# A change to a kernel

A Trainium2 kernel in raw Bass. Each change is traced through the code before it is run; then its result is given, and at the end why.

## The inputs

From the reference program:

~~~python
kernel_name = 'mk_prb_d1_jaxref_r4_6a2564'
_drawn_inputs = setup_inputs
def setup_inputs(seed: int=0):
    np.random.seed(seed)
    _w = jnp.asarray
    def _L0_attn_setup():
        import jax, jax.numpy as jnp
        import numpy as np
        B, T, D = (2, 512, 256)
        H, W = (16, 64)
        HD = D // H
        key = jax.random.key(seed)
        ks = jax.random.split(key, 5)
        s = 0.02
        return {'x': jax.random.normal(ks[0], (B, T, D), dtype=jnp.float32), 'Wqkv': jax.random.normal(ks[1], (3 * D, D), dtype=jnp.float32) * s, 'bqkv': jax.random.normal(ks[2], (3 * D,), dtype=jnp.float32) * s, 'Wo': jax.random.normal(ks[3], (D, D), dtype=jnp.float32) * s, 'bo': jax.random.normal(ks[4], (D,), dtype=jnp.float32) * s}
    _L0_attn_in = _L0_attn_setup()
    def _L0_ffn_setup():
        import jax, jax.numpy as jnp
        import numpy as np
        DIM = 256
        HIDDEN = 768
        SCALE = 1.0 / 127.0
        def _dequant(w_int, dtype):
            return w_int.astype(dtype) * jnp.asarray(SCALE, dtype)
        key = jax.random.key(seed)
        k_x, k_g, k_u, k_d = jax.random.split(key, 4)
        x = jax.random.normal(k_x, (4, 512, DIM), dtype=jnp.float32)
        w_gate = jax.random.randint(k_g, (HIDDEN, DIM), -127, 128, dtype=jnp.int32)
        w_up = jax.random.randint(k_u, (HIDDEN, DIM), -127, 128, dtype=jnp.int32)
        w_down = jax.random.randint(k_d, (DIM, HIDDEN), -127, 128, dtype=jnp.int32)
        return {'x': x, 'w_gate': w_gate, 'w_up': w_up, 'w_down': w_down}
    _L0_ffn_in = _L0_ffn_setup()
    _d = {'L0_attn_x': _L0_attn_in['x'], 'L0_attn_Wqkv': _L0_attn_in['Wqkv'], 'L0_attn_bqkv': _L0_attn_in['bqkv'], 'L0_attn_Wo': _L0_attn_in['Wo'], 'L0_attn_bo': _L0_attn_in['bo'], 'L0_ffn_w_gate': _L0_ffn_in['w_gate'], 'L0_ffn_w_up': _L0_ffn_in['w_up'], 'L0_ffn_w_down': _L0_ffn_in['w_down']}
    _x0 = _d['L0_attn_x']
    _d['L0_attn_x'] = jax.random.normal(jax.random.fold_in(jax.random.key(seed), 1), (1, 4096, 256), dtype=_x0.dtype)
    del _x0
    return _d
def setup_inputs(seed=0):
    import zlib
    import numpy as np
    out = dict(_drawn_inputs(seed))
    spreads = {}
    factors = {'L0_attn_Wqkv': 64.0, 'L0_attn_bqkv': 64.0, 'L0_attn_Wo': 64.0, 'L0_attn_bo': 64.0}
    for name, (base, spread) in spreads.items():
        noise = np.random.default_rng([zlib.crc32(name.encode()), seed]).standard_normal(out[name].shape)
        drawn = base * np.exp(spread * noise) if base else spread * noise
        out[name] = jnp.asarray(drawn.astype(out[name].dtype))
    for name, factor in factors.items():
        out[name] = (out[name] * factor).astype(out[name].dtype)
    return out
~~~

## The kernel

This version passes the check below. Parts that the changes do not touch are left out, as marked.

~~~python
from contextlib import ExitStack
import numpy as np
import concourse.bass as bass
from concourse import mybir
ALU = mybir.AluOpType
ACT = mybir.ActivationFunctionType
AX = mybir.AxisListType
F32 = mybir.dt.float32
F32R = mybir.dt.float32r
BF16 = mybir.dt.bfloat16
I32 = mybir.dt.int32
P = 128
T, D, HID = 4096, 256, 768
H, HD, W = 16, 16, 64
CH = 256
NC = T // CH
TPC = CH // P
KT = D // P
HT = HID // P
NQ = 4
QH = H // NQ
ROWS = 6 * HD + 1
VALID = 6 * HD
SELR = W + 3 * H
NEG = -1.0e38
EPS = 1e-5
QSCALE = 1.0 / float(np.sqrt(HD))
WSCALE = 1.0 / 127.0
VW = HD + 1
PRODUCTS = ((0, 0), (0, 1), (0, 2), (1, 0), (1, 1), (2, 0))
WQKV, WO, WG = 0, KT * 6, KT * 6 + KT * 2
WU = WG + KT * HT
WD = WU + KT * HT
NBLK = WD + HT * 2
def head_of(g):
    return 8 * (g % 2) + g // 2
def window_mask():
    r, s = np.arange(W)[:, None], np.arange(2 * W)[None, :]
    outside = ((s < W) & (s <= r)) | ((s >= W) & (s - W > r))
    return np.where(outside, NEG, 0.0).astype(np.float32)
def shape_constants():
    bf = np.dtype("bfloat16")
    eye = np.eye(W, dtype=np.float32)
    mask = window_mask()
    sel = np.zeros((SELR, H, P), np.float32)
    sel[:W] = mask[:, None, :]
    for part in range(3):
        for g in range(H):
            sel[W + part * H + g, g, :] = 1.0
    krow = np.zeros((2, H, W + CH), np.float32)
    krow[0, :, 0:W] = NEG
    krow = krow.reshape(2, H * (W + CH))
    left = np.zeros((P, W), np.float32)
    left[np.arange(P), np.arange(P) % W] = 1.0
    return {
        "ident": np.eye(P, dtype=np.float32),
        "identb": np.eye(P, dtype=np.float32).astype(bf),
        "pair": np.concatenate([eye, eye], 1).astype(bf),
        "mask4": np.tile(mask[:, None, :], (1, QH, 1)).astype(bf),
        "sel": sel.astype(bf),
        "left": left.astype(bf),
        "qrow": np.ones((1, H * CH), bf),
        "krow": krow.astype(bf),
    }
def layer_program(nc, x, Wqkv, bqkv, Wo, bo, w_gate, w_up, w_down,
                  ident, identb, pair, mask4, sel, left, qrow, krow, out):
    x_c = x.rearrange("a (c j p) d -> (a c) p j d", p=P, j=TPC)
    out_c = out.rearrange("a (c j p) d -> (a c) p j d", p=P, j=TPC)
    bqk_rows = bqkv[0:2 * D].rearrange("(m p) -> m p", p=P)
    bv_row = bqkv[2 * D:3 * D].rearrange("(a n) -> a n", a=1)
    bo_row = bo.rearrange("(a n) -> a n", a=1)
    with ExitStack() as ctx:
        def sb(name, shape, dt):
            return ctx.enter_context(nc.sbuf_tensor(name, shape, dt))
        def sem(name):
            return ctx.enter_context(nc.semaphore(name))
        def bank(name, dt=F32, n=512):
            return ctx.enter_context(nc.psum_tensor(name, [P, n], dt))
        ps_s = [bank(f"ps_s{i}") for i in range(2)]
        ps_t = [bank(f"ps_t{i}") for i in range(2)]
        ps_y = [bank(f"ps_y{i}") for i in range(2)]
        ps_d = [bank(f"ps_d{i}") for i in range(2)]
        identity = sb("identity", [P, P], F32)
        identity_b = sb("identity_b", [P, P], BF16)
        pair_eye = sb("pair_eye", [W, P], BF16)
        mask_quad = sb("mask_quad", [W, QH * P], BF16)
        mask_sel = sb("mask_sel", [SELR, H, P], BF16)
        minus_half = sb("minus_half", [P, TPC], F32)
        eps = sb("eps", [P, TPC], F32)
        one = sb("one", [P, H], F32)
        minus_one = sb("minus_one", [P, H], F32)
        bqk_in = sb("bqk_in", [4, P], F32)
        bqk_rows_dh = sb("bqk_rows_dh", [4, P], F32)
# ... lines 94 to 101 left out
        raw_i = sb("raw_i", [P, 3, HT * D], I32)
        raw_f = raw_i[:].bitcast(F32)
        x_in = sb("x_in", [P, 2, TPC, D], F32)
        stats = sb("stats", [P, TPC, 6], F32)
# ... lines 106 to 110 left out
        xn = sb("xn", [P, TPC, D], F32)
        xT_hi = sb("xT_hi", [P, 2, KT, CH], F32R)
        xT_lo = sb("xT_lo", [P, 2, KT, CH], F32R)
        x_bo = sb("x_bo", [P, 2, TPC, D], F32)
        qk_f = sb("qk_f", [P, 2, 2 * CH], F32)
        q_parts = sb("q_parts", [P, 3, 2, CH], BF16)
        k_parts = sb("k_parts", [P, 3, 2, W + CH], BF16)
        parts = (q_parts[:], k_parts[:, :, :, W:W + CH])
        wide = lambda t: t.rearrange("p (m t) -> p m t", m=2)
        v_f = sb("v_f", [P, TPC * D], F32)
        v_win = sb("v_win", [P, 2, TPC, 2, 2, H, VW], BF16)
        q_aug = [sb(f"q_aug{i}", [ROWS, H // 2, 2, CH], BF16) for i in range(2)]
        k_aug = [sb(f"k_aug{i}", [ROWS, H // 2, 2, W + CH], BF16) for i in range(2)]
        row_max = sb("row_max", [P, 2, H], F32)
        neg_max = sb("neg_max", [P, H], F32)
        neg_max_rest = sb("neg_max_rest", [P, H], F32)
        max_cols = sb("max_cols", [P, SELR], BF16)
        max_rows = sb("max_rows", [SELR, 2, P], BF16)
        p_f = raw_f[:, 0, 0:1024].rearrange("p (b n) -> p b n", b=2)
        p_hi = sb("p_hi", [P, 2, 512], BF16)
        p_lo = sb("p_lo", [P, 2, 512], BF16)
        recip = sb("recip", [P, 2, QH * 2], F32)
        y = sb("y", [P, TPC, D], F32)
        tanh_g = sb("tanh_g", [P, 2, CH], F32)
        h_f = sb("h_f", [P, 2, CH], F32)
        h_hi = sb("h_hi", [P, 2, HT, CH], F32R)
        h_lo = sb("h_lo", [P, 2, HT, CH], F32R)
        yT_hi = sb("yT_hi", [P, KT * CH], F32R)
        yT_lo = sb("yT_lo", [P, KT * CH], F32R)
        out_rows = sb("out_rows", [P, 2, TPC * D], F32)
        rest_sum = sb("rest_sum", [P, 3], F32)
        rest_squares = raw_f[:, 1:3].rearrange("p a n -> p (a n)").bitcast(BF16)
        ones_col = sb("ones_col", [P, 1], F32)
        rest_total = sb("rest_total", [1, 1], F32)
        first_fills = [(one[:], 1.0), (minus_one[:], -1.0), (eps[:], EPS), (minus_half[:], -0.5), (ones_col[:], 1.0)]
        fills = [(v_win[W:P, 1, 1, :, 1, :, 0:HD], 0.0)]
        fills += [(v_win[:, b, j, part, :, :, HD:VW], (1.0, 0.0)[part]) for part in range(2) for b in range(2) for j in range(TPC)]
        fills += [(k_parts[:, :, :, 0:W], 0.0)]
        NSET = len(first_fills) + len(fills)
        s_ident = sem("s_ident")
        s_const = sem("s_const")
        s_raw = [sem(f"s_raw{i}") for i in range(5)]
        s_set = sem("s_set")
# ... lines 154 to 188 left out
        s_max = sem("s_max")
        s_nm = sem("s_nm")
# ... lines 191 to 196 left out
        s_pv = sem("s_pv")
        s_rec = sem("s_rec")
        s_y = sem("s_y")
        s_gu = sem("s_gu")
        s_tanh = sem("s_tanh")
        s_gt = sem("s_gt")
        s_hf = sem("s_hf")
        s_hhi = sem("s_hhi")
        s_hlo = sem("s_hlo")
        s_yT = sem("s_yT")
        s_yhi = sem("s_yhi")
        s_ylo = sem("s_ylo")
        s_out = sem("s_out")
        s_res = sem("s_res")
        s_done = [sem(f"s_done{i}") for i in range(2)]
        NCONST = 7
        QA, KA, VA = 16 * 6, 16 * 6, 16 * 3
        def wait(eng, s, count):
            if count > 0:
                eng.wait_ge(s, count)
        def sweep(step):
            for c in range(1, NC):
                step(c, c % 2)
        def is_last(c, n=1):
            return c >= NC - n
        def is_first(c):
            return c == 0
        def hidden_bank(m):
            return 0 if m in (1, 3) else 1
        def slot_ahead(c, b, k):
            n = k + NQ + 1
            tile = TPC * c + n // NQ
            j = n // NQ
            if tile >= TPC * NC:
                return None
            return tile, j % TPC, (b if j < TPC else 1 - b), n % NQ
        max_cols_T = ps_s[1][:].bitcast(BF16)[0:SELR, 0:P]
        def w_bank(n):
            return (ps_s[0], ps_s[1], ps_t[0])[n % 3]
        block = ctx.enter_context(nc.Block())
        @block.sync
        def _(sp):
            sp.dma_start(x_in[:, 0], x_c[0]).then_inc(s_xin[0], 16)
            sp.dma_start(identity[:], ident).then_inc(s_ident, 16)
            sp.dma_start(raw_qkv[:], Wqkv.rearrange("(o p) d -> p o d", p=P)).then_inc(s_raw[0], 16)
            sp.dma_start(x_in[:, 1], x_c[1]).then_inc(s_xin[1], 16)
            sp.dma_start(bqk_in[:], bqk_rows).then_inc(s_bqin, 16)
            sp.dma_start(bv[:], bv_row.partition_broadcast(P)).then_inc(s_const, 16)
            sp.dma_start(bo_rows[:], bo_row.partition_broadcast(P)).then_inc(s_const, 16)
            sp.dma_start(identity_b[:], identb).then_inc(s_const, 16)
            sp.dma_start(pair_eye[:], pair).then_inc(s_const, 16)
            sp.dma_start(mask_quad[:].rearrange("r (h s) -> r h s", h=QH), mask4).then_inc(s_const, 16)
            sp.dma_start(mask_sel[:], sel).then_inc(s_const, 16)
            sp.dma_start(max_cols[:, 0:W], left).then_inc(s_const, 16)
            for b in range(2):
                sp.dma_start(q_aug[b][VALID:ROWS].rearrange("r h m t -> r (h m t)"), qrow).then_inc(s_augset, 16)
                sp.dma_start(k_aug[b][VALID:ROWS].rearrange("r h m t -> r (h m t)"), krow[b:b + 1]).then_inc(s_augset, 16)
            sp.dma_start(raw_o[:], Wo.rearrange("(o p) d -> p o d", p=P)).then_inc(s_raw[1], 16)
            for n, w in enumerate((w_gate, w_up, w_down)):
# ... lines 256 to 267 left out
            def copy_q(b, slot, part):
                sp.dma_start(q_aug[b][slice(slot, VALID, len(PRODUCTS))].rearrange("r h m t -> r (h m t)"),
                             q_parts[:, part].rearrange("p m t -> p (m t)")).then_inc(s_qaug, 16)
            def copy_k(b, slot, part):
                sp.dma_start(k_aug[b][slice(slot, VALID, len(PRODUCTS))].rearrange("r h m t -> r (h m t)"),
                             k_parts[:, part].rearrange("p m t -> p (m t)")).then_inc(s_kaug, 16)
# ... lines 274 to 286 left out
            def step(c, b):
                c0, c1 = c, c + 1
                if not is_last(c, 2):
                    sp.wait_ge(s_xbo, c1)
                    sp.wait_ge(s_xn, c1)
                    sp.dma_start(x_in[:, b], x_c[c + 2]).then_inc(s_xin[b], 16)
                if not is_last(c):
                    lay_out_qk(c + 1, 1 - b)
                    lay_out_v(c + 1, 1 - b)
                if not is_first(c):
                    sp.wait_ge(s_res, c0)
                    sp.dma_start(out_c[c - 1], out_rows[:, 1 - b].rearrange("p (j d) -> p j d", j=TPC)) \
                        .then_inc(s_done[1 - b], 16)
# ... lines 300 to 309 left out
        def _(pe):
            def dense(dst, stat_hi, stat_lo, mov_hi, mov_lo, first, last):
                pairs = [(stat_hi, mov_hi), (stat_lo, mov_hi), (stat_hi, mov_lo)]
                pairs = [(a, m) for a, m in pairs if a is not None and m is not None]
                for n, (a, m) in enumerate(pairs):
                    mm = pe.matmul(dst, a, m, start=first and n == 0, stop=last and n == len(pairs) - 1,
                                   skip_group_check=True)
                return mm
            def weight_blocks():
                blocks = [(raw_qkv[:, o, k * P:(k + 1) * P], 0) for k in range(KT) for o in range(6)]
                blocks += [(raw_o[:, o, k * P:(k + 1) * P], 1) for k in range(KT) for o in range(2)]
                for n in range(2):
                    src = raw_f[:, n].rearrange("p (o d) -> p o d", o=HT)
                    blocks += [(src[:, o, k * P:(k + 1) * P], 2 + n) for k in range(KT) for o in range(HT)]
                src = raw_f[:, 2].rearrange("p (o d) -> p o d", o=2)
                blocks += [(src[:, o, k * P:(k + 1) * P], 4) for k in range(HT) for o in range(2)]
                return blocks
# ... lines 327 to 340 left out
            def transpose_x(c, bank=ps_d[1]):
                pe.wait_ge(s_xn, c + 1)
                for k in range(KT):
                    for j in range(TPC):
                        mm = pe.transpose(bank[:, k * CH + j * P:k * CH + (j + 1) * P],
                                          xn[:, j, k * P:(k + 1) * P], identity[:])
                mm.then_inc(s_xT, 1)
            def project(c, b, q_or_k, bank):
                for m in range(2):
                    for k in range(KT):
                        blk = WQKV + k * 6 + 2 * q_or_k + m
                        mm = dense(bank[:, m * CH:(m + 1) * CH], w_hi[:, blk], w_lo[:, blk],
                                   xT_hi[:, b, k], xT_lo[:, b, k], k == 0, k == KT - 1)
                mm.then_inc(s_proj, 1)
# ... lines 355 to 363 left out
            def transpose_y(c):
                pe.wait_ge(s_y, 4 * (c + 1))
                for k in range(KT):
                    for j in range(TPC):
                        mm = pe.transpose(ps_d[0][:, k * CH + j * P:k * CH + (j + 1) * P],
                                          y[:, j, k * P:(k + 1) * P], identity[:])
                mm.then_inc(s_yT, 1)
            def output(c, b, j, exact):
                dst = ps_d[0][:, j * D:(j + 1) * D]
                for k in range(KT):
                    tok = slice(k * CH + j * P, k * CH + (j + 1) * P)
                    blk = WO + k * 2
                    dense(dst, yT_hi[:, tok], yT_lo[:, tok],
                          w_hi[:, blk:blk + 2].rearrange("p a n -> p (a n)"),
                          w_lo[:, blk:blk + 2].rearrange("p a n -> p (a n)"), k == 0, False)
                for k in range(HT):
                    blk = WD + k * 2
                    tok = slice(j * P, (j + 1) * P)
                    mm = dense(dst, h_hi[:, b, k, tok], h_lo[:, b, k, tok],
                               w_hi[:, blk:blk + 2].rearrange("p a n -> p (a n)"),
                               None if exact else w_lo[:, blk:blk + 2].rearrange("p a n -> p (a n)"),
                               False, k == HT - 1)
                if j == TPC - 1:
                    mm.then_inc(s_out, 1)
            def gate_up(c, b, m, exact):
                for n, first in enumerate((WG, WU)):
                    for k in range(KT):
                        blk = first + k * HT + m
                        mm = dense(ps_d[hidden_bank(m)][:, n * CH:(n + 1) * CH], w_hi[:, blk],
                                   None if exact else w_lo[:, blk], xT_hi[:, b, k], xT_lo[:, b, k],
                                   k == 0, k == KT - 1)
                mm.then_inc(s_gu, 1)
            def scores_by_query(t, j, b, u):
                n = NQ * t + u
                wait(pe, s_max, n - 1)
                pe.matmul(ps_s[u % 2][:], pair_eye[:], mask_quad[:], start=True, stop=False, skip_group_check=True)
                for i in range(QH):
                    g = QH * u + i
                    for half in range(2):
                        tok = j * P + half * W
                        mm = pe.matmul(ps_s[u % 2][half * W:(half + 1) * W, i * P:(i + 1) * P],
                                       q_aug[b][0:ROWS, g // 2, g % 2, tok:tok + W],
                                       k_aug[b][0:ROWS, g // 2, g % 2, tok:tok + P],
                                       start=False, stop=(i == QH - 1), skip_group_check=True)
                mm.then_inc(s_s, 1)
            def transpose_max(t):
                pe.wait_ge(s_nm, 5 * (t + 1))
                pe.transpose(max_cols_T, max_cols[:], identity_b[:]).then_inc(s_mT, 1)
            def scores_by_key(t, j, b, u):
                n = NQ * t + u
                wait(pe, s_exp, n - 1)
                for i in range(QH):
                    g = QH * u + i
                    pe.matmul(ps_t[u % 2][:, i * P:(i + 1) * P], mask_sel[:, g], max_rows[:, j],
                              start=True, stop=False, skip_group_check=True)
                    for half in range(2):
                        tok = j * P + half * W
                        mm = pe.matmul(ps_t[u % 2][:, i * P + half * W:i * P + (half + 1) * W],
                                       k_aug[b][0:ROWS, g // 2, g % 2, tok:tok + P],
                                       q_aug[b][0:ROWS, g // 2, g % 2, tok:tok + W],
                                       start=False, stop=True, skip_group_check=True)
                mm.then_inc(s_t, 1)
            def weighted_v(t, j, b, u):
# ... lines 427 to 441 left out
            def fillers(c, b, k, exact):
# ... lines 443 to 456 left out
                    if not is_first(c):
                        pe.wait_ge(s_hf, HT * c + 4)
                        transpose_y(c - 1)
                    pe.wait_ge(s_hf, HT * c + 5)
                    gate_up(c, b, 5, exact)
                elif k == 3:
                    transpose_max(TPC * c + 1)
                    if not is_first(c):
                        pe.wait_ge(s_yhi, c)
                        pe.wait_ge(s_ylo, c)
                        pe.wait_ge(s_hhi, HT * c)
                        pe.wait_ge(s_hlo, HT * c)
                        output(c - 1, nb, 0, exact)
                    if not is_last(c, 2):
                        pe.wait_ge(s_hf, HT * c + 6)
                        transpose_x(c + 2)
                elif k == 4:
                    if not is_first(c):
                        output(c - 1, nb, 1, exact)
                    if not is_last(c, 2):
# ... lines 477 to 500 left out
            def add_rests():
                pe.wait_ge(s_rest, 3)
                pe.wait_ge(s_y, 1)
                for n in range(3):
                    mm = pe.matmul(ps_y[0][0:1, 0:1], rest_sum[:, n:n + 1], ones_col[:], start=n == 0, stop=n == 2,
                                   skip_group_check=True)
                mm.then_inc(s_restps, 1)
            def step(c, b, exact):
                for k in range(TPC * NQ):
                    j, u = k // NQ, k % NQ
                    t = TPC * c + j
                    ahead = slot_ahead(c, b, k)
                    if u == 0:
                        pe.wait_ge(s_mrow, t + 1)
                    if ahead is not None:
                        if k == NQ - 1:
                            pe.wait_ge(s_qaug, QA * (c + 2))
                            pe.wait_ge(s_kaug, KA * (c + 2))
                            if is_first(c - 1):
                                pe.wait_ge(s_open, 16)
                        scores_by_query(*ahead)
                    scores_by_key(t, j, b, u)
                    if is_first(c) and k == 4:
                        add_rests()
                    fillers(c, b, k, exact)
                    if k == 1:
                        pe.wait_ge(s_vwin, VA * (c + 1))
                    if is_first(c) and k == 5:
                        pe.wait_ge(s_rest, 4)
                    if k > 0:
                        before = k - 1
                        weighted_v(TPC * c + before // NQ, before // NQ, b, before % NQ)
                    elif not is_first(c):
                        weighted_v(t - 1, 1, 1 - b, NQ - 1)
            def all_steps(exact):
                sweep(lambda c, b: step(c, b, exact))
                weighted_v(2 * NC - 1, 1, 1, NQ - 1)
                pe.wait_ge(s_hf, HT * NC)
                transpose_y(NC - 1)
                pe.wait_ge(s_yhi, NC)
                pe.wait_ge(s_ylo, NC)
                pe.wait_ge(s_hhi, HT * NC)
                pe.wait_ge(s_hlo, HT * NC)
                for j in range(TPC):
                    output(NC - 1, 1, j, exact)
# ... lines 546 to 567 left out
            for n in range(5, NBLK // 4):
                pe.wait_ge(s_wlo, n - 2)
                transpose_weights(n)
            pe.wait_ge(s_const, 16 * NCONST)
            pe.wait_ge(s_augset, 16 * 4)
            pe.wait_ge(s_qaug, QA)
# ... lines 574 to 594 left out
        def _(act):
            def f32(ap):
                return ap.bitcast(F32)
            def normalise(c, b):
                act.wait_ge(s_ln, 4 * (c + 1))
                wait(act, s_xT, c)
                for j in range(TPC):
                    ins = act.activation(xn[:, j], x_in[:, b, j], ACT.Identity, scale=rstd[:, j:j + 1], bias=shift[:, j:j + 1])
                ins.then_inc(s_xn, 1)
            def x_high(c, b, bank=ps_d[1]):
                act.wait_ge(s_xT, c + 1)
                wait(act, s_gu, HT * (c - 1))
                act.activation(xT_hi[:, b].rearrange("p k t -> p (k t)"), bank[:], ACT.Copy).then_inc(s_xhi, 1)
            def qk_out(c, which, bank):
                act.wait_ge(s_proj, 3 * c + which + 1)
# ... lines 610 to 619 left out
            def qk_middle(c, which):
                act.wait_ge(s_qkr, 2 * c + which + 1)
                act.activation(parts[which][:, 1], wide(qk_f[:, which]), ACT.Copy).then_inc(s_qkmid, 1)
            def v_high(c, b):
                act.wait_ge(s_vf, c + 1)
                wait(act, s_pv, 8 * (c - 1))
                wait(act, s_vwin, VA * c)
                act.activation(v_win[:, b, :, 0, 1, :, 0:HD], v_f[:].rearrange("p (j h d) -> p j h d", j=TPC, h=H),
                               ACT.Copy).then_inc(s_vhi, 1)
            def y_high(c):
                act.wait_ge(s_yT, c + 1)
                wait(act, s_out, c)
                act.activation(yT_hi[:], ps_d[0][:], ACT.Copy).then_inc(s_yhi, 1)
            def exponentials(t, u):
                n = NQ * t + u
                act.wait_ge(s_t, n + 1)
                wait(act, s_plo, n - 1)
                act.activation(p_f[:, u % 2], ps_t[u % 2][:], ACT.Exp).then_inc(s_exp, 1)
            def p_high(t, u):
                n = NQ * t + u
                act.wait_ge(s_exp, n + 1)
                wait(act, s_pv, n - 1)
                act.activation(p_hi[:, u % 2], p_f[:, u % 2], ACT.Copy).then_inc(s_phi, 1)
            def gate_tanh(c, m):
                act.wait_ge(s_gu, HT * c + m + 1)
                wait(act, s_gt, HT * c + m - 1)
                src = ps_d[hidden_bank(m)]
                act.activation(tanh_g[:, m % 2], src[:, 0:CH], ACT.Tanh, scale=0.5 * WSCALE).then_inc(s_tanh, 1)
            def h_high(c, b, m):
                act.wait_ge(s_hf, HT * c + m + 1)
                wait(act, s_out, c - 1)
                act.activation(h_hi[:, b, m], h_f[:, m % 2], ACT.Copy).then_inc(s_hhi, 1)
            def max_out(t, j):
                act.wait_ge(s_mT, t + 1)
                wait(act, s_t, NQ * (t - 1))
                act.activation(max_rows[:, j], max_cols_T, ACT.Copy).then_inc(s_mrow, 1)
            def rest_of_weights(n):
                act.wait_ge(s_wlo, NBLK // 4)
                span = slice((WG, WU, WD)[n], (WU, WD, NBLK)[n])
                act.activation(rest_squares[:, n * HT * D:(n + 1) * HT * D], f32(w_lo[:, span].rearrange("p a n -> p (a n)")), ACT.Square,
                               accum_out=rest_sum[:, n:n + 1]).then_inc(s_rest, 1)
            def step(c, b):
                nb = 1 - b
                for k in range(TPC * NQ):
                    j, u = k // NQ, k % NQ
                    t = TPC * c + j
                    exponentials(t, u)
                    if u == NQ - 1 and not (is_last(c) and j == 1):
                        max_out(t + 1, 1 - j)
                    p_high(t, u)
                    if k < 4:
                        h_high(c, b, k + 2)
                    elif k >= 6 and not is_last(c):
                        h_high(c + 1, nb, k - 6)
                    if k == 2 and not is_first(c):
                        y_high(c - 1)
                    elif k in (4, 5) and not is_last(c, 2):
                        qk_out(c + 2, k - 4, bank=ps_d[5 - k])
                    if k < 3:
                        gate_tanh(c, k + 3)
                    elif k >= 5 and not is_last(c):
                        gate_tanh(c + 1, k - 5)
                    if is_first(c) and k < 3:
                        rest_of_weights(k)
                    if k == 1 and not is_last(c):
                        v_high(c + 1, nb)
                    elif k in (5, 6) and not is_last(c, 2):
                        qk_middle(c + 2, k - 5)
                    if k == 2 and not is_last(c, 2):
                        normalise(c + 2, b)
                    elif k == 3 and not is_last(c, 2):
                        x_high(c + 2, b)
            def weights_high(n):
                act.wait_ge(s_wT, n + 1)
                act.activation(w_hi[:, 4 * n:4 * n + 4].rearrange("p a n -> p (a n)"), w_bank(n)[:],
                               ACT.Copy).then_inc(s_whi, 1)
            normalise(0, 0)
            act.wait_ge(s_bqin, 16)
            act.activation(bqk_rows_dh[:].rearrange("m (d h) -> m d h", d=HD), bqk_in[:].rearrange("m (h d) -> m d h", d=HD),
                           ACT.Copy).then_inc(s_bqr, 1)
            for n in range(3):
                weights_high(n)
            x_high(0, 0, bank=ps_y[1])
            normalise(1, 1)
            act.wait_ge(s_bqT, 1)
            act.activation(bqk[:], ps_t[1][:, 0:4], ACT.Copy).then_inc(s_bq, 1)
            act.activation(bq_scaled[:], ps_t[1][:, 0:2], ACT.Copy, scale=QSCALE).then_inc(s_bq, 1)
            act.wait_ge(s_bq, 2)
            act.wait_ge(s_set, NSET)
# ... lines 709 to 731 left out
        def _(dve):
            def f32(ap):
                return ap.bitcast(F32)
            def moments(c, b):
                dve.wait_ge(s_xin[b], 16 * ((c - b) // 2 + 1))
                wait(dve, s_ln, 4 * c)
                for j in range(TPC):
                    ins = dve.bn_stats(stats[:, j], x_in[:, b, j])
                ins.then_inc(s_stats, 1)
            def mean_and_variance(c):
                for j in range(TPC):
                    ins = dve.bn_aggr(meanvar[:, j], stats[:, j])
                ins.then_inc(s_mv, 1)
            def x_low(c, b, bank=ps_d[1]):
                dve.wait_ge(s_xhi, c + 1)
                dve.tensor_tensor(xT_lo[:, b].rearrange("p k t -> p (k t)"), bank[:],
                                  f32(xT_hi[:, b].rearrange("p k t -> p (k t)")), ALU.subtract).then_inc(s_xlo, 1)
            def v_out(c, bank=ps_d[1]):
                dve.wait_ge(s_proj, 3 * c + 3)
                if is_first(c):
                    dve.wait_ge(s_const, 16 * NCONST)
                wait(dve, s_vlo, c)
                dve.tensor_tensor(v_f[:].rearrange("p (j n) -> p j n", j=TPC), bank[:].rearrange("p (j n) -> p j n", j=TPC),
                                  bv[:].rearrange("p (a n) -> p a n", a=1).to_broadcast([P, TPC, D]), ALU.add).then_inc(s_vf, 1)
            def halo(c):
                dve.wait_ge(s_kaug, KA * c)
                dve.tensor_copy(k_parts[:, :, :, 0:W], k_parts[:, :, :, CH:CH + W]).then_inc(s_halo, 1)
            def y_low(c):
                dve.wait_ge(s_yhi, c + 1)
                dve.tensor_tensor(yT_lo[:], ps_d[0][:], f32(yT_hi[:]), ALU.subtract).then_inc(s_ylo, 1)
            def residual(c, b):
                dve.wait_ge(s_out, c + 1)
                dve.wait_ge(s_xbo, c + 1)
                wait(dve, s_done[b], 16 * ((c - b) // 2))
                dve.tensor_tensor(out_rows[:, b], ps_d[0][:], x_bo[:, b].rearrange("p j d -> p (j d)"), ALU.add).then_inc(s_res, 1)
            def maxima(t, j, u):
                n = NQ * t + u
                dve.wait_ge(s_s, n + 1)
                if u == 0:
                    wait(dve, s_nm, 5 * (t - 1))
                dve.tensor_reduce(row_max[:, j, QH * u:QH * u + QH], ps_s[u % 2][:].rearrange("p (h s) -> p h s", h=QH),
                                  AX.X, ALU.max).then_inc(s_max, 1)
            def p_low(t, u):
                n = NQ * t + u
                dve.wait_ge(s_phi, n + 1)
                dve.tensor_tensor(p_lo[:, u % 2], p_f[:, u % 2], p_hi[:, u % 2], ALU.subtract).then_inc(s_plo, 1)
            def hidden(c, m):
                dve.wait_ge(s_tanh, HT * c + m + 1)
                src = ps_d[hidden_bank(m)]
                dve.scalar_tensor_tensor(tanh_g[:, m % 2], tanh_g[:, m % 2], 1.0, src[:, 0:CH], ALU.add, ALU.mult).then_inc(s_gt, 1)
                dve.wait_ge(s_gt, HT * c + m + 1)
                wait(dve, s_hhi, HT * c + m - 1)
                wait(dve, s_hlo, HT * c + m - 1)
                dve.scalar_tensor_tensor(h_f[:, m % 2], tanh_g[:, m % 2], 0.5 * WSCALE ** 3, src[:, CH:2 * CH],
                                         ALU.mult, ALU.mult).then_inc(s_hf, 1)
            def normalise_y(c, t, j, n8):
                dve.wait_ge(s_pv, NQ * t + 2 * n8 + 2)
                if n8 == 0 and j == 0:
                    wait(dve, s_yT, c)
                v = ps_y[n8][:, 0:8 * 2 * VW].rearrange("p (h m a v) -> p h m a v", h=4, m=2, a=2)
                for half in range(2):
                    rows = slice(half * W, (half + 1) * W)
                    ins = dve.reciprocal(recip[rows, n8].rearrange("p (h m) -> p h m", m=2), v[rows, :, :, half, HD])
                ins.then_inc(s_rec, 1)
                dve.wait_ge(s_rec, 2 * t + n8 + 1)
                for half in range(2):
                    rows = slice(half * W, (half + 1) * W)
                    dst = y[rows, j].rearrange("p (m h d) -> p h m d", m=2, h=8)[:, 4 * n8:4 * n8 + 4]
                    r = recip[rows, n8].rearrange("p (h m a) -> p h m a", m=2, a=1).to_broadcast([W, 4, 2, HD])
                    ins = dve.tensor_tensor(dst, v[rows, :, :, half, 0:HD], r, ALU.mult)
                ins.then_inc(s_y, 1)
            def step(c, b):
                nb = 1 - b
                for k in range(TPC * NQ):
                    j, u = k // NQ, k % NQ
                    t = TPC * c + j
                    if k > 0:
                        p_low(TPC * c + (k - 1) // NQ, (k - 1) % NQ)
                    elif not is_first(c):
                        p_low(t - 1, NQ - 1)
                    ahead = slot_ahead(c, b, k)
                    if ahead is not None:
                        maxima(ahead[0], ahead[1], ahead[3])
                    if k == 1 and not is_first(c):
                        normalise_y(c - 1, t - 1, 1, 1)
                    elif k in (3, 7):
                        normalise_y(c, t, j, 0)
                    elif k == 5:
                        normalise_y(c, t - 1, 0, 1)
                    if k == 0:
                        hidden(c, 3)
                        if not is_last(c):
                            v_out(c + 1)
                        if not is_last(c, 2):
                            moments(c + 2, b)
                    elif k == 1:
                        if not is_last(c, 2):
                            dve.wait_ge(s_stats, c + 3)
                        hidden(c, 4)
                        if not is_last(c, 2):
                            mean_and_variance(c + 2)
                    elif k == 2:
                        if not is_first(c):
                            y_low(c - 1)
                        hidden(c, 5)
                    elif k == 3 and not is_last(c, 2):
                        x_low(c + 2, b)
                    elif k == 4:
                        if not is_first(c):
                            residual(c - 1, nb)
                        if not is_last(c, 2):
                            halo(c + 2)
                        if is_first(c):
                            dve.wait_ge(s_restps, 1)
                            dve.tensor_copy(rest_total[:], ps_y[0][0:1, 0:1]).then_inc(s_rest, 1)
                    elif k >= 6 and not is_last(c):
                        if k == 6:
                            hidden(c + 1, 0)
                        hidden(c + 1, k - 5)
            def weights_low(n):
                dve.wait_ge(s_whi, n + 1)
                span = slice(4 * n, 4 * n + 4)
                dve.tensor_tensor(w_lo[:, span].rearrange("p a n -> p (a n)"), w_bank(n)[:],
                                  f32(w_hi[:, span].rearrange("p a n -> p (a n)")), ALU.subtract).then_inc(s_wlo, 1)
            def weights_from_int(n):
                dve.wait_ge(s_raw[2 + n], 16)
                dve.tensor_copy(raw_f[:, n], raw_i[:, n]).then_inc(s_int, 1)
            moments(0, 0)
            dve.wait_ge(s_stats, 1)
# ... lines 861 to 891 left out
        def _(pool):
            def scale_and_shift(c, b):
                pool.wait_ge(s_mv, c + 1)
                wait(pool, s_xn, c)
                pool.tensor_tensor(var_eps[:], meanvar[:, :, 1], eps[:], ALU.add).then_inc(s_ln, 1)
                pool.tensor_tensor(neg_mean[:], meanvar[:, :, 0], minus_one[:, 0:TPC], ALU.mult).then_inc(s_ln, 1)
                pool.wait_ge(s_ln, 4 * c + 2)
                pool.tensor_tensor(rstd[:], var_eps[:], minus_half[:], ALU.pow).then_inc(s_ln, 1)
                pool.wait_ge(s_ln, 4 * c + 3)
                pool.tensor_tensor(shift[:], neg_mean[:], rstd[:], ALU.mult).then_inc(s_ln, 1)
            def qk_rest(c, which):
                pool.wait_ge(s_qkhi, 4 * c + 2 * which + 2)
                pool.wait_ge(s_qkf, 4 * c + 2 * which + 2)
                pool.tensor_tensor(wide(qk_f[:, which]), wide(qk_f[:, which]), parts[which][:, 0], ALU.subtract).then_inc(s_qkr, 1)
            def qk_low(c, which):
                pool.wait_ge(s_qkmid, 2 * c + which + 1)
                pool.tensor_tensor(parts[which][:, 2], wide(qk_f[:, which]), parts[which][:, 1], ALU.subtract).then_inc(s_qklo, 1)
            def v_low(c, b):
                pool.wait_ge(s_vhi, c + 1)
                pool.tensor_tensor(v_win[:, b, :, 1, 1, :, 0:HD], v_f[:].rearrange("p (j h d) -> p j h d", j=TPC, h=H),
                                   v_win[:, b, :, 0, 1, :, 0:HD], ALU.subtract).then_inc(s_vlo, 1)
            def add_bo(c, b):
                pool.wait_ge(s_xin[b], 16 * ((c - b) // 2 + 1))
                wait(pool, s_res, c - 1)
                pool.tensor_tensor(x_bo[:, b], x_in[:, b],
                                   bo_rows[:].rearrange("p (a n) -> p a n", a=1).to_broadcast([P, TPC, D]), ALU.add).then_inc(s_xbo, 1)
            def h_low(c, b, m):
                pool.wait_ge(s_hhi, HT * c + m + 1)
                pool.tensor_tensor(h_lo[:, b, m], h_f[:, m % 2], h_hi[:, b, m].bitcast(F32), ALU.subtract).then_inc(s_hlo, 1)
            def max_parts(t, j):
                base = 5 * t
                pool.wait_ge(s_max, NQ * (t + 1))
                wait(pool, s_mT, t)
                parts = [max_cols[:, W + H * n:W + H * (n + 1)] for n in range(3)]
                pool.tensor_tensor(neg_max[:], row_max[:, j], minus_one[:], ALU.mult).then_inc(s_nm, 1)
                pool.tensor_tensor(parts[0], row_max[:, j], minus_one[:], ALU.mult).then_inc(s_nm, 1)
                pool.wait_ge(s_nm, base + 2)
                pool.tensor_tensor(neg_max_rest[:], neg_max[:], parts[0], ALU.subtract).then_inc(s_nm, 1)
                pool.wait_ge(s_nm, base + 3)
                pool.tensor_tensor(parts[1], neg_max_rest[:], one[:], ALU.mult).then_inc(s_nm, 1)
                pool.wait_ge(s_nm, base + 4)
                pool.tensor_tensor(parts[2], neg_max_rest[:], parts[1], ALU.subtract).then_inc(s_nm, 1)
            def step(c, b):
                h_low(c, b, 2)
                if not is_last(c, 2):
                    scale_and_shift(c + 2, b)
                max_parts(TPC * c + 1, 1)
                h_low(c, b, 3)
                if not is_last(c):
                    v_low(c + 1, 1 - b)
                h_low(c, b, 4)
                h_low(c, b, 5)
                if not is_last(c, 2):
                    qk_rest(c + 2, 0)
                if not is_last(c):
                    add_bo(c + 1, 1 - b)
                if not is_last(c, 2):
                    qk_rest(c + 2, 1)
                    qk_low(c + 2, 0)
                if not is_last(c):
                    max_parts(TPC * c + 2, 0)
                    h_low(c + 1, 1 - b, 0)
                if not is_last(c, 2):
                    qk_low(c + 2, 1)
                if not is_last(c):
                    h_low(c + 1, 1 - b, 1)
            def fill(n, tile, first_value):
                wait(pool, s_set, n)
                pool.memset(tile, first_value).then_inc(s_set, 1)
            for n, (tile, first_value) in enumerate(first_fills):
                fill(n, tile, first_value)
            pool.wait_ge(s_set, len(first_fills))
            scale_and_shift(0, 0)
            pool.wait_ge(s_ln, 4)
            for n, (tile, first_value) in enumerate(fills):
                fill(len(first_fills) + n, tile, first_value)
            pool.wait_ge(s_set, NSET)
            scale_and_shift(1, 1)
# ... lines 970 to 974 left out
            v_low(0, 0)
            pool.wait_ge(s_const, 16 * NCONST)
            add_bo(0, 0)
            qk_rest(1, 0)
# ... lines 979 to 986 left out
_INS = ["L0_attn_x", "L0_attn_Wqkv", "L0_attn_bqkv", "L0_attn_Wo", "L0_attn_bo",
        "L0_ffn_w_gate", "L0_ffn_w_up", "L0_ffn_w_down"]
def kernel(**inputs):
# ... lines 990 to 994 left out
    for name, a in named.items():
        arrays[f"in_{name}"] = a
        args.append(nc.dram_tensor(f"in_{name}", a.shape, mybir.dt.from_np(a.dtype), kind="ExternalInput").ap())
    out = nc.dram_tensor("out_rows_dram", (1, T, D), F32, kind="ExternalOutput").ap()
# ... lines 999 to 1002 left out
~~~

## The check

Each version is built for the chip and then run in the instruction-level simulator with its race detector on. The run must end, and the outputs must be finite and agree with the reference within bounds. A version can fail by a data race, a semaphore race, a deadlock, NaN or inf, wrong values, a read of memory that it has not written, or a refusal by the build. The simulator fills memory that was never written with NaN and refuses most reads of bytes that still belong to an earlier tile. The race detector takes semaphore waits and drains, with what follows from them, as order. Queue order serves between TensorE's matmuls and transposes, except in the row-tile case below; on another engine it does not order a compute instruction's write after an earlier compute instruction's read, whatever the distance. It also counts as data races, when nothing orders them, two engines on one PSUM bank and 32-partition quadrant, reads included; two matmuls from different row tiles of one tiling mode into one bank and quadrant; and two Pool instructions in which different Q7 cores both read or both write the same 16 partitions, the cores being counted from each operand's start partition. A wait on an engine's compute instruction covers its earlier compute instructions. Most reads of SBUF or PSUM bytes last written under another tensor's name are refused, padding included.

## Change 1, to the kernel above

~~~diff
--- before.py
+++ after.py
@@ -40,7 +40,6 @@
     return np.where(outside, NEG, 0.0).astype(np.float32)
 def shape_constants():
     bf = np.dtype("bfloat16")
-    eye = np.eye(W, dtype=np.float32)
     mask = window_mask()
     sel = np.zeros((SELR, H, P), np.float32)
     sel[:W] = mask[:, None, :]
@@ -55,15 +54,14 @@
     return {
         "ident": np.eye(P, dtype=np.float32),
         "identb": np.eye(P, dtype=np.float32).astype(bf),
-        "pair": np.concatenate([eye, eye], 1).astype(bf),
-        "mask4": np.tile(mask[:, None, :], (1, QH, 1)).astype(bf),
+        "mask2": np.concatenate([mask, mask], 0),
         "sel": sel.astype(bf),
         "left": left.astype(bf),
         "qrow": np.ones((1, H * CH), bf),
         "krow": krow.astype(bf),
     }
 def layer_program(nc, x, Wqkv, bqkv, Wo, bo, w_gate, w_up, w_down,
-                  ident, identb, pair, mask4, sel, left, qrow, krow, out):
+                  ident, identb, mask2, sel, left, qrow, krow, out):
     x_c = x.rearrange("a (c j p) d -> (a c) p j d", p=P, j=TPC)
     out_c = out.rearrange("a (c j p) d -> (a c) p j d", p=P, j=TPC)
     bqk_rows = bqkv[0:2 * D].rearrange("(m p) -> m p", p=P)
@@ -82,8 +80,7 @@
         ps_d = [bank(f"ps_d{i}") for i in range(2)]
         identity = sb("identity", [P, P], F32)
         identity_b = sb("identity_b", [P, P], BF16)
-        pair_eye = sb("pair_eye", [W, P], BF16)
-        mask_quad = sb("mask_quad", [W, QH * P], BF16)
+        mask_rows = sb("mask_rows", [P, P], F32)
         mask_sel = sb("mask_sel", [SELR, H, P], BF16)
         minus_half = sb("minus_half", [P, TPC], F32)
         eps = sb("eps", [P, TPC], F32)
@@ -121,18 +118,18 @@
         v_win = sb("v_win", [P, 2, TPC, 2, 2, H, VW], BF16)
         q_aug = [sb(f"q_aug{i}", [ROWS, H // 2, 2, CH], BF16) for i in range(2)]
         k_aug = [sb(f"k_aug{i}", [ROWS, H // 2, 2, W + CH], BF16) for i in range(2)]
-        row_max = sb("row_max", [P, 2, H], F32)
-        neg_max = sb("neg_max", [P, H], F32)
+        neg_max = sb("neg_max", [P, 2, H], F32)
         neg_max_rest = sb("neg_max_rest", [P, H], F32)
         max_cols = sb("max_cols", [P, SELR], BF16)
         max_rows = sb("max_rows", [SELR, 2, P], BF16)
         p_f = raw_f[:, 0, 0:1024].rearrange("p (b n) -> p b n", b=2)
+        masked = raw_f[:, 0, 1024:1536].bitcast(BF16).rearrange("p (b h s) -> p b h s", b=2, h=QH)
         p_hi = sb("p_hi", [P, 2, 512], BF16)
         p_lo = sb("p_lo", [P, 2, 512], BF16)
         recip = sb("recip", [P, 2, QH * 2], F32)
         y = sb("y", [P, TPC, D], F32)
         tanh_g = sb("tanh_g", [P, 2, CH], F32)
-        h_f = sb("h_f", [P, 2, CH], F32)
+        h_f = sb("h_f", [P, 3, CH], F32)
         h_hi = sb("h_hi", [P, 2, HT, CH], F32R)
         h_lo = sb("h_lo", [P, 2, HT, CH], F32R)
         yT_hi = sb("yT_hi", [P, KT * CH], F32R)
@@ -209,7 +206,7 @@
         s_out = sem("s_out")
         s_res = sem("s_res")
         s_done = [sem(f"s_done{i}") for i in range(2)]
-        NCONST = 7
+        NCONST = 6
         QA, KA, VA = 16 * 6, 16 * 6, 16 * 3
         def wait(eng, s, count):
             if count > 0:
@@ -244,8 +241,7 @@
             sp.dma_start(bv[:], bv_row.partition_broadcast(P)).then_inc(s_const, 16)
             sp.dma_start(bo_rows[:], bo_row.partition_broadcast(P)).then_inc(s_const, 16)
             sp.dma_start(identity_b[:], identb).then_inc(s_const, 16)
-            sp.dma_start(pair_eye[:], pair).then_inc(s_const, 16)
-            sp.dma_start(mask_quad[:].rearrange("r (h s) -> r h s", h=QH), mask4).then_inc(s_const, 16)
+            sp.dma_start(mask_rows[:], mask2).then_inc(s_const, 16)
             sp.dma_start(mask_sel[:], sel).then_inc(s_const, 16)
             sp.dma_start(max_cols[:, 0:W], left).then_inc(s_const, 16)
             for b in range(2):
@@ -396,7 +392,6 @@
             def scores_by_query(t, j, b, u):
                 n = NQ * t + u
                 wait(pe, s_max, n - 1)
-                pe.matmul(ps_s[u % 2][:], pair_eye[:], mask_quad[:], start=True, stop=False, skip_group_check=True)
                 for i in range(QH):
                     g = QH * u + i
                     for half in range(2):
@@ -404,10 +399,10 @@
                         mm = pe.matmul(ps_s[u % 2][half * W:(half + 1) * W, i * P:(i + 1) * P],
                                        q_aug[b][0:ROWS, g // 2, g % 2, tok:tok + W],
                                        k_aug[b][0:ROWS, g // 2, g % 2, tok:tok + P],
-                                       start=False, stop=(i == QH - 1), skip_group_check=True)
+                                       start=True, stop=True, skip_group_check=True)
                 mm.then_inc(s_s, 1)
             def transpose_max(t):
-                pe.wait_ge(s_nm, 5 * (t + 1))
+                pe.wait_ge(s_nm, 4 * (t + 1))
                 pe.transpose(max_cols_T, max_cols[:], identity_b[:]).then_inc(s_mT, 1)
             def scores_by_key(t, j, b, u):
                 n = NQ * t + u
@@ -460,13 +455,13 @@
                     pe.wait_ge(s_hf, HT * c + 5)
                     gate_up(c, b, 5, exact)
                 elif k == 3:
-                    transpose_max(TPC * c + 1)
                     if not is_first(c):
                         pe.wait_ge(s_yhi, c)
                         pe.wait_ge(s_ylo, c)
                         pe.wait_ge(s_hhi, HT * c)
                         pe.wait_ge(s_hlo, HT * c)
                         output(c - 1, nb, 0, exact)
+                    transpose_max(TPC * c + 1)
                     if not is_last(c, 2):
                         pe.wait_ge(s_hf, HT * c + 6)
                         transpose_x(c + 2)
@@ -648,7 +643,7 @@
             def h_high(c, b, m):
                 act.wait_ge(s_hf, HT * c + m + 1)
                 wait(act, s_out, c - 1)
-                act.activation(h_hi[:, b, m], h_f[:, m % 2], ACT.Copy).then_inc(s_hhi, 1)
+                act.activation(h_hi[:, b, m], h_f[:, m % 3], ACT.Copy).then_inc(s_hhi, 1)
             def max_out(t, j):
                 act.wait_ge(s_mT, t + 1)
                 wait(act, s_t, NQ * (t - 1))
@@ -664,9 +659,9 @@
                     j, u = k // NQ, k % NQ
                     t = TPC * c + j
                     exponentials(t, u)
+                    p_high(t, u)
                     if u == NQ - 1 and not (is_last(c) and j == 1):
                         max_out(t + 1, 1 - j)
-                    p_high(t, u)
                     if k < 4:
                         h_high(c, b, k + 2)
                     elif k >= 6 and not is_last(c):
@@ -768,9 +763,12 @@
                 n = NQ * t + u
                 dve.wait_ge(s_s, n + 1)
                 if u == 0:
-                    wait(dve, s_nm, 5 * (t - 1))
-                dve.tensor_reduce(row_max[:, j, QH * u:QH * u + QH], ps_s[u % 2][:].rearrange("p (h s) -> p h s", h=QH),
-                                  AX.X, ALU.max).then_inc(s_max, 1)
+                    wait(dve, s_nm, 4 * (t - 1))
+                for i in range(QH):
+                    g = QH * u + i
+                    ins = dve.tensor_tensor_reduce(masked[:, u % 2, i], ps_s[u % 2][:, i * P:(i + 1) * P], mask_rows[:],
+                                                   -1.0, -2.0 * NEG, ALU.add, ALU.min, neg_max[:, j, g:g + 1])
+                ins.then_inc(s_max, 1)
             def p_low(t, u):
                 n = NQ * t + u
                 dve.wait_ge(s_phi, n + 1)
@@ -780,19 +778,16 @@
                 src = ps_d[hidden_bank(m)]
                 dve.scalar_tensor_tensor(tanh_g[:, m % 2], tanh_g[:, m % 2], 1.0, src[:, 0:CH], ALU.add, ALU.mult).then_inc(s_gt, 1)
                 dve.wait_ge(s_gt, HT * c + m + 1)
-                wait(dve, s_hhi, HT * c + m - 1)
-                wait(dve, s_hlo, HT * c + m - 1)
-                dve.scalar_tensor_tensor(h_f[:, m % 2], tanh_g[:, m % 2], 0.5 * WSCALE ** 3, src[:, CH:2 * CH],
+                wait(dve, s_hhi, HT * c + m - 2)
+                wait(dve, s_hlo, HT * c + m - 2)
+                dve.scalar_tensor_tensor(h_f[:, m % 3], tanh_g[:, m % 2], 0.5 * WSCALE ** 3, src[:, CH:2 * CH],
                                          ALU.mult, ALU.mult).then_inc(s_hf, 1)
             def normalise_y(c, t, j, n8):
                 dve.wait_ge(s_pv, NQ * t + 2 * n8 + 2)
                 if n8 == 0 and j == 0:
                     wait(dve, s_yT, c)
                 v = ps_y[n8][:, 0:8 * 2 * VW].rearrange("p (h m a v) -> p h m a v", h=4, m=2, a=2)
-                for half in range(2):
-                    rows = slice(half * W, (half + 1) * W)
-                    ins = dve.reciprocal(recip[rows, n8].rearrange("p (h m) -> p h m", m=2), v[rows, :, :, half, HD])
-                ins.then_inc(s_rec, 1)
+                dve.reciprocal(recip[:, n8].rearrange("p (h m) -> p h m", m=2), v[:, :, :, 0, HD]).then_inc(s_rec, 1)
                 dve.wait_ge(s_rec, 2 * t + n8 + 1)
                 for half in range(2):
                     rows = slice(half * W, (half + 1) * W)
@@ -827,9 +822,8 @@
                     elif k == 1:
                         if not is_last(c, 2):
                             dve.wait_ge(s_stats, c + 3)
+                            mean_and_variance(c + 2)
                         hidden(c, 4)
-                        if not is_last(c, 2):
-                            mean_and_variance(c + 2)
                     elif k == 2:
                         if not is_first(c):
                             y_low(c - 1)
@@ -917,19 +911,18 @@
                                    bo_rows[:].rearrange("p (a n) -> p a n", a=1).to_broadcast([P, TPC, D]), ALU.add).then_inc(s_xbo, 1)
             def h_low(c, b, m):
                 pool.wait_ge(s_hhi, HT * c + m + 1)
-                pool.tensor_tensor(h_lo[:, b, m], h_f[:, m % 2], h_hi[:, b, m].bitcast(F32), ALU.subtract).then_inc(s_hlo, 1)
+                pool.tensor_tensor(h_lo[:, b, m], h_f[:, m % 3], h_hi[:, b, m].bitcast(F32), ALU.subtract).then_inc(s_hlo, 1)
             def max_parts(t, j):
-                base = 5 * t
+                base = 4 * t
                 pool.wait_ge(s_max, NQ * (t + 1))
                 wait(pool, s_mT, t)
                 parts = [max_cols[:, W + H * n:W + H * (n + 1)] for n in range(3)]
-                pool.tensor_tensor(neg_max[:], row_max[:, j], minus_one[:], ALU.mult).then_inc(s_nm, 1)
-                pool.tensor_tensor(parts[0], row_max[:, j], minus_one[:], ALU.mult).then_inc(s_nm, 1)
+                pool.tensor_tensor(parts[0], neg_max[:, j], one[:], ALU.mult).then_inc(s_nm, 1)
+                pool.wait_ge(s_nm, base + 1)
+                pool.tensor_tensor(neg_max_rest[:], neg_max[:, j], parts[0], ALU.subtract).then_inc(s_nm, 1)
                 pool.wait_ge(s_nm, base + 2)
-                pool.tensor_tensor(neg_max_rest[:], neg_max[:], parts[0], ALU.subtract).then_inc(s_nm, 1)
+                pool.tensor_tensor(parts[1], neg_max_rest[:], one[:], ALU.mult).then_inc(s_nm, 1)
                 pool.wait_ge(s_nm, base + 3)
-                pool.tensor_tensor(parts[1], neg_max_rest[:], one[:], ALU.mult).then_inc(s_nm, 1)
-                pool.wait_ge(s_nm, base + 4)
                 pool.tensor_tensor(parts[2], neg_max_rest[:], parts[1], ALU.subtract).then_inc(s_nm, 1)
             def step(c, b):
                 h_low(c, b, 2)
@@ -943,13 +936,11 @@
                 h_low(c, b, 5)
                 if not is_last(c, 2):
                     qk_rest(c + 2, 0)
-                if not is_last(c):
-                    add_bo(c + 1, 1 - b)
-                if not is_last(c, 2):
                     qk_rest(c + 2, 1)
                     qk_low(c + 2, 0)
                 if not is_last(c):
                     max_parts(TPC * c + 2, 0)
+                    add_bo(c + 1, 1 - b)
                     h_low(c + 1, 1 - b, 0)
                 if not is_last(c, 2):
                     qk_low(c + 2, 1)
~~~

### Trace

1. Hunks in order.
 - `shape_constants` and the parameters: `pair` and `mask4` go, and `mask2` [128,128] fp32 comes.
 - SBUF: `mask_rows` replaces `pair_eye` and `mask_quad`. `row_max` goes, `neg_max` becomes [P,2,H], `masked` overlays `raw_f[:,0,1024:1536]`, and `h_f` has three slots.
 - `NCONST` is 6, with one constant DMA fewer.
 - `scores_by_query`: the mask matmul goes, and each score matmul has start and stop set.
 - `s_nm` counts 4 per tile. `transpose_max` at k=3 follows `output`.
 - ACT: `h_high` uses m%3, and `p_high` precedes `max_out`.
 - DVE: four `tensor_tensor_reduce` per `maxima`, `hidden` waits m-2, one reciprocal over all rows, and `mean_and_variance` before `hidden(c,4)`.
 - Pool: `h_low` uses m%3, `max_parts` has four instructions, and `add_bo` moves later.

2. Constants. The `s_const` DMAs are bv, bo_rows, identity_b, mask_rows, mask_sel and max_cols, six in all, so 96 is reachable and complete. `maxima` has no wait of its own for `mask_rows`, but PE does `pe.wait_ge(s_const, 16 * NCONST)` before the visible hand-over to scores, and DVE waits `s_s`. `v_out(0)` waits the full count too. Dictionary order matches the parameter order; the body of `kernel` is partly left out.

3. PSUM starts. Could one start flag destroy another block? Half 0 writes partitions 0-63 and half 1 writes 64-127, 128 columns per i. The Trainium skill's PSUM page says that a start clears bits over the bank and quadrants, not data. Each block is one matmul with K=97 and nothing accumulates afterwards, so earlier columns keep their data.

4. Reduction values. `-1.0, -2.0 * NEG, ALU.add, ALU.min` gives (score + mask) * -1, with a minimum seeded by 2e38, which is minus the row maximum. In the first window, the krow value adds about -1e38 and the mask another -1e38. The sum is about -2e38, finite in fp32 and in the bf16 `masked`. Partition half*64+r gets mask row r from `np.concatenate([mask, mask], 0)`, which is the right row. One input is PSUM and one is SBUF, and `neg_max` is fp32. The operands are legal for VectorE.

5. `masked` bytes. 512 fp32 words are 1024 bf16 = 2*4*128. They lie after `p_f` (0:1024) and outside `rest_squares`, which takes rows 1 and 2. Could the w_gate staging still be read there? Gate blocks are 16 to 27, transpose groups 4 to 6, and PE issues groups 5 to 17 before its `s_augset` wait and the attention work; `transpose_weights` and the preamble are partly left out. TensorE program order and `s_s` then put these reads before DVE's write. Reuse of a slot at n+2 goes through `wait(pe, s_max, n - 1)` for query n, then `s_s`, so n-2 has finished. Nothing reads `masked`.

6. `neg_max` and `s_nm`. Tile 0 raises `s_nm` 1..4, with waits 1, 2 and 3 before each dependent instruction. Tile 5 has base 20 and waits 21, 22, 23. Tile 31 ends at 128, and `transpose_max(31)` waits 128. Before tile t overwrites slot j, DVE waits 4*(t-1), so tile t-2 is fully consumed. `parts[0]` waits `s_mT` ≥ t. `neg_max_rest` of the next tile is written after base+1, which covers the previous tile's last reader.

7. Moved transpose. Is there a cycle at k=3? For c=1, `output(0,..)` waits `s_yhi` 1, `s_ylo` 1, `s_hhi` 6 and `s_hlo` 6. The first two come from ACT and DVE at k=2, the others from items of chunk 0. None of them needs tile 3's transpose. ACT's `max_out` at k=3 is the first to need it, after `p_high`, which needs `s_pv` ≥ n-1 and so only `weighted_v` of k=1, issued on PE at k=2. `transpose_max(3)` needs `s_max` 16: DVE's k=2 handles u=3 of tile 3, before `y_low`. The pool gate before it, `s_mv`, is now raised earlier at DVE k=1. Progress continues through c=15, where the guards drop the c+2 work.

8. Bank `ps_s[1]`. The transpose follows the reduction of u=3 through `s_nm`. The next write of that bank is u=1 at k=4, after `pe.wait_ge(s_mrow, t + 1)`, hence after ACT's read. At k=3 the ahead query uses `ps_s[0]`. No bank collision arises from delaying either instruction.

9. `h_f` slots. Six items per chunk is a multiple of three, so m%3 continues across chunks. Item 6c+m overwrites item 6c+m-3, and the waits `HT * c + m - 2` on `s_hhi` and `s_hlo` mean exactly that item is finished on both readers. For c=0, m=3 they are 1 and 1. `tanh_g` keeps m%2: `gate_tanh(c,5)` waits `s_gu`, and the PE waited `s_hf` 6c+5 before `gate_up(5)`, which covers the second read of item 3. The other fillers are partly left out and unchanged.

10. Statistics move. `moments(c+2)` waits `s_ln` 4(c+2), so Pool's reads of `meanvar` for c+1 are complete; `s_stats` c+3 guards the aggregate. Order remains closed.

11. `add_bo(c+1)` now waits behind `max_parts(2c+2)`. It needs `s_res` ≥ c, from DVE k=4 of the same step, while the max needs DVE k=6. Its signal `s_xbo` is awaited by SP in step c+1 and by DVE in step c+2 k=4. Slot 1-b was read by `residual(c-1)`, closed by that `s_res` wait. No loop back to step c appears.

12. Reciprocal. Rows 64-127 used to take a=1 and now take a=0. Are the two denominators equal? The fill writes `v_win[:, b, j, part, :, :, HD:VW]` with 1.0 or 0.0 over both windows, so the extra column sums the same P values for both. The PSUM view carries `a` as a free axis on all rows, and 4*2*2*17 = 272 columns fit the bank. Whether both windows are written for all 128 rows lies in `weighted_v`, partly left out; the printed layout suits a joint product. Shapes [P,4,2] agree. The `s_pv` wait covers the whole read, and the count of `s_rec` stays one per call.

13. Space: `h_f` adds 1 KiB and `mask_rows` 512 B, `mask_quad` and `pair_eye` free 1280 B, and the `row_max`/`neg_max` change frees 64 B. Net growth is about 200 B.

14. Weighing: no printed line leaves a race, a cycle or a changed value. The riskiest new access is the a=0 denominator on rows 64-127, closed by the fill over both windows. A smaller risk is the use of the fused reduction. The forecast is a pass.

Verdict before the run: it passes the check (chance of passing: 84 in 100).

### Result

The version passed the check. It also gave the right result on a Trainium2 chip.

## Why change 1 passed

A near version was refused by the build:

~~~text
AssertionError: ran out of SBUF while allocating tensor out_rows (dt.float32[128, 2, 512]); need 4096B, have 4000B (base=225344, top=229344)
  line 990, in kernel: layer_program(nc, *args, out)
  line 137, in layer_program: out_rows = sb("out_rows", [P, 2, TPC * D], F32)
  line 72, in sb: return ctx.enter_context(nc.sbuf_tensor(name, shape, dt))
~~~

From that version to this one:

~~~diff
--- before.py
+++ after.py
@@ -82,5 +82,4 @@
         identity_b = sb("identity_b", [P, P], BF16)
         mask_rows = sb("mask_rows", [P, P], F32)
-        masked = sb("masked", [P, 2, QH, P], BF16)
         mask_sel = sb("mask_sel", [SELR, H, P], BF16)
         minus_half = sb("minus_half", [P, TPC], F32)
@@ -125,4 +124,5 @@
         max_rows = sb("max_rows", [SELR, 2, P], BF16)
         p_f = raw_f[:, 0, 0:1024].rearrange("p (b n) -> p b n", b=2)
+        masked = raw_f[:, 0, 1024:1536].bitcast(BF16).rearrange("p (b h s) -> p b h s", b=2, h=QH)
         p_hi = sb("p_hi", [P, 2, 512], BF16)
         p_lo = sb("p_lo", [P, 2, 512], BF16)
~~~

The easiest place to break was memory for the new reduction output. The near version gave `masked` its own tile, `sb("masked", [P, 2, QH, P], BF16)`: 2 × 4 × 128 × 2 = 2048 B per partition. The build stopped at `out_rows`: "need 4096B, have 4000B", 96 B short. This version writes `masked = raw_f[:, 0, 1024:1536].bitcast(BF16)`, which allocates nothing. The same point then has 4000 + 2048 = 6048 B, leaving 1952 B after `out_rows` for `rest_sum`, `ones_col` and `rest_total`. The deciding limit comes from the build message; the sizes come from the code.

The overlay must also be free. `p_f` takes words 0 to 1023 of the row and `rest_squares` takes `raw_f[:, 1:3]`, so words 1024 to 1535 clash with neither. Their earlier use is the w_gate staging, blocks 16 to 27. PE transposes those in groups 4 to 6 before the printed `pe.wait_ge(s_augset, 16 * 4)`, and each `maxima` starts with `dve.wait_ge(s_s, n + 1)`, raised by later PE work. That step rests partly on left-out preamble lines. The passing run reports no race there.

The trace in hindsight. Step 5 carries the decision: it shows that the overlay's bytes are free. One count in it is false: "PE issues groups 5 to 17". `NBLK` is 52, so `range(5, NBLK // 4)` gives groups 5 to 12; the ordering argument stands.

Step 13's net growth recounts to 1536 − 1280 − 64 = 192 B, but it formed no total and did not note that a separate `masked` would add 2048 B and overflow. Steps 5, 9 and 12 lean on left-out lines (preamble, fillers, `weighted_v`). The pass settles the a=0 denominator on rows 64-127, the fused reduction, and the overlay order in the simulator; the chip run gave the right result too.

To carry over. When a change adds a scratch output to a nearly full SBUF, add up its bytes against the remaining room; if it is laid over an older buffer instead, check its range against every other view and order its first write after the old data's last read.
